# A change to a kernel

A Trainium2 kernel in Tile. Each change is traced through the code before it is run; then its result is given, and at the end why.

## The kernel

This version passes the check below. Parts that the changes do not touch are left out, as marked.

~~~python
import math
from contextlib import ExitStack
import numpy as np
import concourse.bass as bass
import concourse.tile as tile
from concourse import mybir
from concourse._compat import with_exitstack
from concourse.masks import make_identity
F32 = mybir.dt.float32
F32R = mybir.dt.float32r
I32 = mybir.dt.int32
U32 = mybir.dt.uint32
# ... lines 13 to 17 left out
P = 128
S = 2048
D = 128
NT = S // P
CW = 512
NC = S // CW
TC = CW // P
E = 8
NH = 16
HD = 8
NG = 4
NEG = -1.0e30
NK = 32
KD = 64
NP = NK // 2
KLEN = 2304
KPAD = P - 1
XT = (S - 1) // P
WTN = 516
@with_exitstack
# ... lines 38 to 48 stand in the diff
        loads[turn["load"] % 3].dma_start(out=t, in_=src)
        turn["load"] += 1
        return t
    def evac(dst, src):
        if turn["evac"] % 2:
            nc.scalar.copy(dst, src)
        else:
            nc.vector.tensor_copy(dst, src)
        turn["evac"] += 1
# ... lines 58 to 63 left out
    def transpose(dst, src):
        pin(nc.tensor.transpose(dst, src, ident))
# ... lines 66 to 93 left out
    before = const.tile([P, P], F32, name="before")
# ... lines 95 to 99 left out
    iota_xi = const.tile([P, XT], I32, name="iota_xi")
    nc.gpsimd.iota(iota_xi, pattern=[[1, XT]], base=0, channel_multiplier=0)
    iota_x = const.tile([P, XT], F32, name="iota_x")
# ... lines 103 to 111 left out
    for c in range(NC):
# ... lines 113 to 131 left out
    def layernorm_chunk(src, dst, c):
        stats = small.tile([P, TC, 6], F32, tag="ln_stats", name="ln_stats")
        mv = small.tile([P, TC, 2], F32, tag="ln_mv", name="ln_mv")
        for t in range(TC):
            nc.vector.bn_stats(stats[:, t, :], src[:, c * TC + t, :])
            nc.vector.bn_aggr(mv[:, t, :], stats[:, t, :])
        rstd = inv_sqrt(small, mv[:, :, 1], [P, TC], "ln")
        for t in range(TC):
            nc.vector.tensor_scalar(
                dst[:, c * TC + t, :], src[:, c * TC + t, :],
                mv[:, t, 0:1], rstd[:, t : t + 1], ALU.subtract, ALU.mult,
            )
    def layernorm(src, dst):
        for c in range(NC):
            layernorm_chunk(src, dst, c)
    def transposed(psum, src, dst):
        for c in range(NC):
            ps = psum.tile([P, CW], F32, tag="tp", name="tp")
            for t in range(TC):
                nc.tensor.transpose(ps[:, t * P : (t + 1) * P], src[:, c * TC + t, :], ident)
            evac(dst[:, c * CW : (c + 1) * CW], ps)
    def normed(psum, want_natural=False):
        xn = act.tile([P, NT, D], F32, tag="xn", name="xn")
        layernorm(x, xn)
        xnT = act.tile([P, S], F32, tag="xnT", name="xnT")
        transposed(psum, xn, xnT)
        return xn, xnT
    def bias_rows(dst, row, n):
        mm(dst, ones[0:1, :], row.unsqueeze(1).to_broadcast([1, n, row.shape[1]]), stop=False)
# ... lines 161 to 163 left out
    def project_to_x(psum, lhsT, weight, row, scale):
        for c in range(NC):
            ps = psum.tile([P, TC, D], F32, tag="tp", name="proj")
# ... lines 167 to 173 left out
    def top2(pool, logits):
        NT = logits.shape[1]
# ... lines 176 to 179 left out
        def wide(v):
            return v.unsqueeze(2).to_broadcast([P, NT, E])
        idx = iota.unsqueeze(1).to_broadcast([P, NT, E])
        idx8 = iota8.unsqueeze(1).to_broadcast([P, NT, E])
# ... lines 184 to 192 left out
        rest = t3("rest")
        nc.vector.scalar_tensor_tensor(rest, oh1, NEG, logits, ALU.mult, ALU.add)
        m2, i2, oh2 = first_max(rest, "2")
# ... lines 196 to 203 left out
    def l0_ffn(w):
        with tc.tile_pool(name="l0f_ps", bufs=2, space=PSUM) as psum:
            _, xnT = normed(psum)
            project_to_x(psum, xnT, w["weff"], w["l0_b"], 0.5)
    def l0_weights(pool):
        w = {n: load(pool, n) for n in ("l0_WT", "l0_VT", "l0_CT", "l0_b", "qk", "ov")}
        with tc.tile_pool(name="l0w_ps", bufs=1, space=PSUM) as psum:
            ps = psum.tile([P, D], F32, name="weff_ps")
            mm(ps, w["l0_VT"], w["l0_CT"])
            w["weff"] = pool.tile([P, D], F32, name="weff")
            nc.vector.tensor_tensor(w["weff"], ps, w["l0_WT"], ALU.add)
        return w
    def l0_attn(w):
        scale = 1.0 / math.sqrt(D)
        half = S // 2
        with ExitStack() as es:
            sb1 = es.enter_context(tc.tile_pool(name="l0a1", bufs=1))
            sb = es.enter_context(tc.tile_pool(name="l0a", bufs=2))
            zT = sb1.tile([P, S], F32, name="zT")
            v = sb1.tile([P, NT, D], F32, name="v")
            with tc.tile_pool(name="l0a_pre", bufs=2, space=PSUM) as psum:
                _, xnT = normed(psum)
                for c in range(NC):
                    ps = psum.tile([P, CW], F32, tag="tp", name="z_ps")
                    mm(ps, w["qk"], xnT[:, c * CW : (c + 1) * CW])
                    evac(zT[:, c * CW : (c + 1) * CW], ps)
                    pv = psum.tile([P, TC, D], F32, tag="pv", name="v_ps")
                    for t in range(TC):
                        i = c * TC + t
                        mm(pv[:, t, :], xnT[:, i * P : (i + 1) * P], w["ov"])
                    evac(v[:, c * TC : (c + 1) * TC, :], pv)
            ps_s = es.enter_context(tc.tile_pool(name="l0a_s", bufs=3, space=PSUM))
            ps_1 = es.enter_context(tc.tile_pool(name="l0a_1", bufs=1, space=PSUM))
            for i in range(NT):
                n = (i + 1) * P
                nh = (n + half - 1) // half
                pr = sb.tile([P, S], F32, tag="pr", name="pr")
                mx = small.tile([P, 2], F32, tag="a_mx", name="a_mx")
                den = small.tile([P, 2], F32, tag="a_den", name="a_den")
                parts = []
                for h in range(nh):
                    wd = min(half, n - h * half)
                    sc = ps_s.tile([P, half], F32, tag="sc", name="sc")
                    for k0 in range(0, wd, CW):
                        kw = min(CW, wd - k0)
                        mm(sc[:, k0 : k0 + kw], zT[:, i * P : (i + 1) * P],
                           xnT[:, h * half + k0 : h * half + k0 + kw])
# ... lines 251 to 255 left out
                    parts.append((sc, wd))
# ... lines 257 to 259 left out
                for h, (sc, wd) in enumerate(parts):
# ... lines 261 to 267 left out
                prT = sb.tile([P, S], F32, tag="prT", name="prT")
                for k0 in range(0, i + 1, TC):
# ... lines 270 to 275 left out
                    evac(prT[:, k0 * P : (k0 + kn) * P], pt[:, : kn * P])
# ... lines 277 to 280 left out
    def krylov(kd):
        with ExitStack() as es:
            sb = es.enter_context(tc.tile_pool(name="kr", bufs=1))
# ... lines 284 to 286 left out
            shift, aT, bT, cT = (load(sb, n) for n in ("shift", "aT", "bT", "cT"))
            blk = sb.tile([P, P], F32, name="blk")
            nc.vector.memset(blk, 0.0)
            nc.vector.memset(blk[0:KD, 0:KD], 1.0)
            nc.vector.memset(blk[KD:P, KD:P], 1.0)
# ... lines 292 to 307 left out
            nc.vector.tensor_copy(A, shift.unsqueeze(1).to_broadcast([P, NP, P]))
            nc.vector.tensor_copy(A[0:KD, :, KD - 1], an[0:KD, :])
            nc.vector.tensor_copy(A[KD:P, :, P - 1], an[KD:P, :])
            AT = mats.tile([P, NP, P], F32, tag="AT", name="AT")
            for q in range(0, NP, TC):
# ... lines 313 to 315 left out
                evac(AT[:, q : q + TC, :], ps)
            L = sb.tile([P, NP, KD], F32, name="L")
            nc.vector.tensor_copy(L[:, :, 0], cT)
            NR = S // KD
            R = sb.tile([P, NP, NR], F32, name="R")
            nc.vector.tensor_copy(R[:, :, 0], bT)
            def grow(vecs, mat, n):
# ... lines 323 to 325 left out
                evac(vecs[:, :, n : 2 * n], ps)
            def squared(lhsT, rhs, tag):
                new = mats.tile([P, NP, P], F32, tag=tag, name=tag)
                for q in range(0, NP, TC):
# ... lines 330 to 332 left out
                    evac(new[:, q : q + TC, :], ps)
                return new
            power = 1
            while True:
                if power < KD:
                    grow(L, A, power)
                else:
                    grow(R, AT, power // KD)
                power *= 2
                if power == S:
                    break
                A2 = squared(AT, A, "A") if 2 * power < S else None
                AT = squared(A, AT, "AT")
                A = A2
            Rb = sb.tile([P, NP, KD], F32, name="Rb")
            nc.vector.memset(Rb, 0.0)
            nc.vector.tensor_copy(Rb[0:KD, :, 0:NR], R[0:KD, :, :])
            nc.vector.tensor_copy(Rb[KD:P, :, NR : 2 * NR], R[KD:P, :, :])
            kk = sb.tile([P, NP // 2, KD], F32, name="kk")
            ps = ps_m.tile([P, NP // 2, KD], F32, tag="km", name="kk_ps")
            for p in range(NP):
                r0 = (p % 2) * KD
                mm(ps[r0 : r0 + KD, p // 2, :], Rb[:, p, :], L[:, p, :])
            nc.vector.tensor_copy(kk, ps)
            zero = sb.tile([NK, KPAD], F32, name="zero")
            nc.vector.memset(zero, 0.0)
            nc.sync.dma_start(out=kd[:, 0:KPAD], in_=zero)
            rows = kd.rearrange("(q s) m -> s q m", s=4)
            for s in range(4):
                nc.sync.dma_start(
                    out=rows[s][:, KPAD : KPAD + S].rearrange("q (j i) -> j q i", i=KD),
                    in_=kk[s * NR : (s + 1) * NR, :, :],
                )
    def l1_conv(kd):
        HP = 8
        DH = D // NK
        with ExitStack() as es:
            sb1 = es.enter_context(tc.tile_pool(name="cv1", bufs=1))
            sb = es.enter_context(tc.tile_pool(name="cv", bufs=4))
            psum = es.enter_context(tc.tile_pool(name="cv_ps", bufs=2, space=PSUM))
            xn = act.tile([P, NT, D], F32, tag="xn", name="xn")
            layernorm(x, xn)
            rev = sb1.tile([P, NT, D], F32, name="rev")
            for c in range(NC):
                ps = psum.tile([P, TC, D], F32, tag="rv", name="rev_ps")
                mm(ps, anti, xn[:, c * TC : (c + 1) * TC, :])
                evac(rev[:, c * TC : (c + 1) * TC, :], ps)
            for hg in range(NK // HP):
                py = psum.tile([P, NT, HP * DH], F32, tag="py", name="py")
                for hh in range(HP):
                    h = hg * HP + hh
                    tz = sb.tile([P, S], F32, tag="tz", name="tz")
                    loads[h % 2].dma_start(
                        out=tz,
                        in_=bass.AP(tensor=kd.tensor, offset=kd.offset + h * KLEN, ap=[[1, P], [1, S]]),
# ... lines 388 to 394 left out
    def l1_ffn(w):
        HB = 2
        with ExitStack() as es:
            sb1 = es.enter_context(tc.tile_pool(name="m1", bufs=1))
            sb = es.enter_context(tc.tile_pool(name="m", bufs=3))
            psum = es.enter_context(tc.tile_pool(name="m_ps", bufs=2, space=PSUM))
            _, xnT = normed(psum)
            pl = psum.tile([P, NT, E], F32, tag="tp", name="pl")
            for i in range(NT):
                mm(pl[:, i, :], xnT[:, i * P : (i + 1) * P], w["l1_gT"])
            logits = sb1.tile([P, NT, E], F32, name="logits")
            nc.vector.tensor_copy(logits, pl)
            (p1, _, oh1), (p2, _, oh2) = top2(sb1, logits)
            gate = sb1.tile([P, NT, E], F32, name="gate")
            g2 = sb1.tile([P, NT, E], F32, name="g2")
            nc.vector.tensor_tensor(gate, oh1, p1.unsqueeze(2).to_broadcast([P, NT, E]), ALU.mult)
            nc.vector.tensor_tensor(g2, oh2, p2.unsqueeze(2).to_broadcast([P, NT, E]), ALU.mult)
            nc.vector.tensor_tensor(gate, gate, g2, ALU.add)
            nc.vector.tensor_scalar_mul(gate, gate, 0.5)
            for c in range(NC):
                xc = xnT[:, c * CW : (c + 1) * CW]
                for e in range(E):
                    hid = sb.tile([P, HB, CW], F32, tag="hid", name="hid")
                    for hb in range(HB):
                        p_1 = psum.tile([P, CW], F32, tag="h1", name="h1")
                        p_2 = psum.tile([P, CW], F32, tag="h2", name="h2")
                        mm(p_1, w["l1_w12T"][:, e, hb * P : (hb + 1) * P], xc)
                        mm(p_2, w["l1_w12T"][:, e, (HB + hb) * P : (HB + hb + 1) * P], xc)
# ... lines 423 to 425 left out
                    for t in range(TC):
                        for hb in range(HB):
                            mm(po[:, t, :], hid[:, hb, t * P : (t + 1) * P], w["l1_w3T"][:, e, hb, :],
# ... lines 429 to 434 left out
    def l2_weights(pool):
        w = {}
        with tc.tile_pool(name="l2i", bufs=1) as tmp:
            for n in ("l2_wgT", "l2_wuT", "l2_wdT"):
                wi = load(tmp, n, dtype=I32)
                w[n] = pool.tile(list(wi.shape), F32, tag=n, name=n)
                nc.vector.tensor_copy(w[n], wi)
                nc.vector.tensor_scalar_mul(w[n], w[n], float(np.float32(1.0 / 127.0)))
        return w
    def l2_ffn(w):
        HB = 3
        with ExitStack() as es:
            sb = es.enter_context(tc.tile_pool(name="f2", bufs=2))
            psum = es.enter_context(tc.tile_pool(name="f2_ps", bufs=2, space=PSUM))
            _, xnT = normed(psum)
            for c in range(NC):
                xc = xnT[:, c * CW : (c + 1) * CW]
                hid = sb.tile([P, HB, CW], F32, tag="hid", name="hid")
                for hb in range(HB):
                    pg = psum.tile([P, CW], F32, tag="pg", name="pg")
                    pu = psum.tile([P, CW], F32, tag="pu", name="pu")
                    mm(pg, w["l2_wgT"][:, hb * P : (hb + 1) * P], xc)
                    mm(pu, w["l2_wuT"][:, hb * P : (hb + 1) * P], xc)
                    nc.scalar.activation(hid[:, hb, :], pg, AF.Silu)
                    nc.vector.tensor_tensor(hid[:, hb, :], hid[:, hb, :], pu, ALU.mult)
                po = psum.tile([P, TC, D], F32, tag="po", name="po")
                for t in range(TC):
                    for hb in range(HB):
                        mm(po[:, t, :], hid[:, hb, t * P : (t + 1) * P], w["l2_wdT"][:, hb, :],
                           start=hb == 0, stop=hb == HB - 1)
                add_to_x(c, po, 0.5)
    def split_rows(pool, tag):
        hi = pool.tile([P, CW], F32R, tag=tag + "_hi", name=tag + "_hi")
        lo = pool.tile([P, CW], F32R, tag=tag + "_lo", name=tag + "_lo")
        return hi, lo
    def heads_attention(es, psum, project, v_of, causal, exp_scale, finish):
# ... lines 471 to 522 stand in the diff
        def score(u, t, kc, p):
            qc, g = u
            qp, mx = queries[u]
            diag = causal and kc == qc
            wd = (t + 1) * P if diag else CW
            sc = ps_s.tile([P, 2, CW], F32, tag="sc", name="sn")
            for j in range(2):
                r = slice(j * KD, (j + 1) * KD)
                mm(sc[:, j, :wd], qp[r, p, t * P : (t + 1) * P],
                   kp[r, 2 * g + p, kc * CW : kc * CW + wd])
            if diag:
                nc.vector.tensor_tensor(
                    sc[:, :, wd - P : wd], sc[:, :, wd - P : wd],
                    mask_qk.unsqueeze(1).to_broadcast([P, 2, P]), ALU.add,
                )
            nc.vector.tensor_reduce(mx[:, t, 2 * p : 2 * p + 2, kc], sc[:, :, :wd], AX.X, ALU.max)
        def maxima(u):
            qc, g = u
            qp, mx = queries[u]
            nk = qc + 1 if causal else NC
            m = small.tile([P, TC, 4], F32, tag="h_m", name="h_m")
            nc.vector.tensor_reduce(m, mx[:, :, :, :nk], AX.X, ALU.max, negate=True)
# ... lines 545 to 550 left out
            pt = psum.tile([8, CW], F32, tag="tp", name="mt_ps")
# ... lines 552 to 556 left out
            nc.scalar.copy(mT, pt)
            for s in range(4):
                r = (s % 2) * KD + KR
                nc.sync.dma_start(
                    out=qp[r : r + 2, s // 2, :].bitcast(F32), in_=mT[2 * s : 2 * s + 2, :].bitcast(F32)
# ... lines 562 to 564 left out
        def weight(u, kb, p):
            qc, g = u
            qp, _ = queries[u]
            diag = causal and kb >= qc * TC
            off = (kb - qc * TC) * P if diag else 0
            tiles = []
            for j in range(2):
                sc = psum.tile([P, CW], F32, tag="tp", name="st")
                r = slice(j * KD, (j + 1) * KD)
                mm(sc[:, off:], kp[r, 2 * g + p, kb * P : (kb + 1) * P], qp[r, p, off:])
                tiles.append(sc)
            for sc in tiles:
# ... lines 577 to 582 left out
                weighted.setdefault((u, kb), []).append(pr)
        def accumulate(u, kb):
            qc, g = u
            nkb = (qc + 1) * TC if causal else NT
            off = (kb - qc * TC) * P if causal and kb >= qc * TC else 0
# ... lines 588 to 590 left out
            for s, pr in enumerate(weighted.pop((u, kb))):
                v0 = (4 * g + s) * HV
                mm(av[s * 32 : (s + 1) * 32, off:], va_flat[:, kb, v0 : v0 + 32],
# ... lines 594 to 596 left out
        def close(u):
            qc, g = u
            if g == 0:
                contexts[qc] = sp.tile([P, TC, D], F32, tag="ctx_c", name="ctx_c")
            ot = small.tile([P, CW], F32, tag="h_ot", name="h_ot")
            nc.scalar.copy(ot, outs.pop(u))
            yield 1
            pt = psum.tile([P, TC, P], F32, tag="tp", name="ot_ps")
# ... lines 605 to 608 left out
            nc.vector.reciprocal(rd, pt4[:, :, :, HD])
            nc.vector.tensor_tensor(
                contexts[qc][:, :, g * 32 : (g + 1) * 32].rearrange("p t (s d) -> p t s d", d=HD),
                pt4[:, :, :, 0:HD], rd.unsqueeze(3).to_broadcast([P, TC, 4, HD]), ALU.mult,
            )
            if g == NG - 1:
                yield 1
                ctx_c = contexts.pop(qc)
                ps = psum.tile([P, CW], F32, tag="tp", name="ctx_tp")
                for t in range(TC):
                    transpose(ps[:, t * P : (t + 1) * P], ctx_c[:, t, :])
                ctxT = sp.tile([P, CW], F32, tag="ctxT", name="ctxT")
# ... lines 621 to 631 stand in the diff
        ready = {}
        last = None
        def run(tasks):
            for _, task in tasks:
                after = next(task, None)
# ... lines 637 to 643 stand in the diff
            w = weights[nw] if nw < len(weights) else None
            if w and ready.get(w[0], n + 1) > n:
                w = None
            if s and units.index(s[0]) > units.index(weights[nw][0]) + 2:
                s = None
            if s and s[1:] == (0, 0):
                k = units.index(s[0]) + 1
                if k < len(units):
                    begin(units[k])
# ... lines 653 to 667 left out
            if s and (ns == len(scores) or scores[ns][0] != s[0]):
# ... lines 669 to 672 left out
    def rope_attention(pre, wp, causal):
        with ExitStack() as es:
            sb1 = es.enter_context(tc.tile_pool(name=pre + "1", bufs=1))
            sb = es.enter_context(tc.tile_pool(name=pre + "2", bufs=2))
            psum = es.enter_context(tc.tile_pool(name=pre + "_ps", bufs=3, space=PSUM))
            _, xnT = normed(psum)
            cols = wp[pre + "_bcol"]
            tables = {}
            def table(name, c):
                if (name, c) not in tables:
                    t = sb.tile([P, CW], F32, tag=name, name=name)
                    nc.scalar.dma_start(out=t, in_=a[f"{pre}_{name}"][:, c * CW : (c + 1) * CW])
                    tables[name, c] = t
                return tables[name, c]
            def project(which, c, hi, lo):
                sl = slice(c * CW, (c + 1) * CW)
                n = 0 if which == "q" else 2
                halves = []
                for half, name in (("A", "cos"), ("B", "sin")):
                    ps = psum.tile([P, CW], F32, tag="tp", name="pj")
                    mm(ps, wp[f"{pre}_{which}{half}"], xnT[:, sl])
                    t = sb.tile([P, CW], F32, tag="rot", name="rot")
                    nc.vector.scalar_tensor_tensor(
                        t, ps, cols[:, n : n + 1], table(name, c), ALU.add, ALU.mult
                    )
                    halves.append(t)
                    n += 1
                nc.gpsimd.tensor_tensor(halves[0], halves[0], halves[1], ALU.add)
                nc.scalar.copy(hi, halves[0])
                nc.gpsimd.tensor_tensor(lo, halves[0], hi.bitcast(F32), ALU.subtract)
            def v_of(c):
                ps = psum.tile([P, TC, D], F32, tag="tp", name="v_ps")
                bias_rows(ps, wp[pre + "_bv"], TC)
                for t in range(TC):
                    i = c * TC + t
                    mm(ps[:, t, :], xnT[:, i * P : (i + 1) * P], wp[pre + "_v"],
# ... lines 709 to 712 left out
                ps = psum.tile([P, TC, D], F32, tag="tp", name="proj")
# ... lines 714 to 718 left out
            heads_attention(es, psum, project, v_of, causal, 1.0 / math.sqrt(HD), finish)
    def rope_weights(pool, pre):
        names = ("qA", "qB", "kA", "kB", "bcol", "v", "bv", "o", "bo")
        return {f"{pre}_{n}": load(pool, f"{pre}_{n}") for n in names}
    def l3_block(w):
        with ExitStack() as blk:
            keep = blk.enter_context(tc.tile_pool(name="b3", bufs=1))
            y = keep.tile([P, NT, D], F32, name="y")
            with ExitStack() as es:
                sb1 = es.enter_context(tc.tile_pool(name="b3a", bufs=1))
                sb = es.enter_context(tc.tile_pool(name="b3b", bufs=2))
                psum = es.enter_context(tc.tile_pool(name="b3_ps", bufs=3, space=PSUM))
                src, srcT = normed(psum)
                def project(which, c, hi, lo):
                    ps = psum.tile([P, CW], F32, tag="tp", name=which + "_ps")
                    mm(ps, w["b3_" + which], srcT[:, c * CW : (c + 1) * CW])
                    full = sb.tile([P, CW], F32, tag="full", name="full")
                    nc.vector.tensor_copy(full, ps)
                    if which == "q":
                        ps = psum.tile([P, CW], F32, tag="tp", name="t_ps")
                        mm(ps, w["b3_sw"], full)
                        sg = sb.tile([P, CW], F32, tag="sg", name="sg")
                        nc.scalar.activation(sg, ps, AF.Tanh, scale=0.5)
                        nc.vector.scalar_tensor_tensor(full, sg, 1.0, full, ALU.add, ALU.mult)
                    nc.scalar.copy(hi, full)
                    nc.gpsimd.tensor_tensor(lo, full, hi.bitcast(F32), ALU.subtract)
                def v_of(c):
                    ps = psum.tile([P, TC, D], F32, tag="tp", name="v_ps")
# ... lines 747 to 750 left out
                def finish(c, ctxT):
                    ps = psum.tile([P, CW], F32, tag="tp", name="g_ps")
# ... lines 753 to 758 left out
                    ps = psum.tile([P, TC, D], F32, tag="tp", name="o_ps")
                    for t in range(TC):
                        mm(ps[:, t, :], sg[:, t * P : (t + 1) * P], w["b3_o"])
                    ts_ = slice(c * TC, (c + 1) * TC)
                    nc.vector.tensor_tensor(y[:, ts_, :], src[:, ts_, :], ps, ALU.add)
                heads_attention(es, psum, project, v_of, False, 1.0 / math.sqrt(HD), finish)
            routed_experts(w, y)
    def routed_experts(w, y):
        with ExitStack() as es:
            sb1 = es.enter_context(tc.tile_pool(name="b3c", bufs=1))
            sb = es.enter_context(tc.tile_pool(name="b3d", bufs=2))
            fetch = es.enter_context(tc.tile_pool(name="b3f", bufs=6))
            psum = es.enter_context(tc.tile_pool(name="b3e_ps", bufs=4, space=PSUM))
            ps_h = es.enter_context(tc.tile_pool(name="b3h_ps", bufs=3, space=PSUM))
            ps_o = es.enter_context(tc.tile_pool(name="b3o_ps", bufs=1, space=PSUM))
            F = 256
            FB = F // P
            def bc(row, n):
                return row.unsqueeze(1).to_broadcast([P, n, row.shape[1]])
# ... lines 778 to 784 stand in the diff
            rw = sb1.tile([P, NT], F32, name="rw")
# ... lines 786 to 794 stand in the diff
                layernorm_chunk(y, xx, c)
                nc.vector.tensor_tensor(xc, xc, bc(w["b3_n1g"], TC), ALU.mult)
                nc.vector.tensor_tensor(xc, xc, bc(w["b3_n1b"], TC), ALU.add)
                ps = psum.tile([P, CW], F32, tag="tp", name="xx_tp")
                for t in range(TC):
                    transpose(ps[:, t * P : (t + 1) * P], xx[:, c * TC + t, :])
                xT = sb.tile([P, CW], F32, tag="xT", name="xT")
                nc.scalar.copy(xT, ps)
# ... lines 803 to 808 left out
                wsum = sb.tile([P, TC], F32, tag="wsum", name="wsum")
                nc.vector.tensor_tensor(wsum, p1, p2, ALU.add)
                nc.vector.tensor_tensor(chosen[:, ts_], i1, i2, ALU.max)
                nc.vector.tensor_tensor(oh[:, ts_, :], col(chosen[:, ts_]), bc(iota, TC), ALU.is_equal)
                pr = psum.tile([P, 2, TC, E], F32, tag="tp", name="rank_ps")
                mm(pr[:, 0, :, :], before, oh[:, ts_, :])
                mm(pr[:, 1, :, :], ones, oh[:, ts_, :])
# ... lines 816 to 819 left out
                nc.vector.tensor_tensor(r3, pr[:, 0, :, :], count[:, ts_, :], ALU.add)
                nc.vector.tensor_tensor(r3, r3, oh[:, ts_, :], ALU.mult)
                nc.vector.tensor_reduce(rank[:, ts_], r3, AX.X, ALU.add)
                row = sb.tile([P, TC], F32, tag="row", name="row")
                nc.vector.scalar_tensor_tensor(row, chosen[:, ts_], float(S), rank[:, ts_], ALU.mult, ALU.add)
                row_i = sb.tile([P, TC], U32, tag="row_i", name="row_i")
                nc.vector.tensor_copy(row_i, row)
                for t in range(TC):
                    nc.gpsimd.indirect_dma_start(
                        xg[:, :], bass.IndirectOffsetOnAxis(ap=row_i[:, t : t + 1], axis=0),
                        xx[:, c * TC + t, :], None,
                    )
                r3 = sb.tile([P, TC, E], F32, tag="r3", name="r3")
                nc.vector.tensor_tensor(r3, oh[:, ts_, :], bc(w["b3_rs"], TC), ALU.mult)
# ... lines 834 to 840 stand in the diff
            nc.vector.tensor_scalar(n_i, count[:, NT, :], 1.0, -1.0, ALU.max, ALU.add)
            nc.vector.tensor_single_scalar(n_i, n_i, 7, op=ALU.logical_shift_right)
            extra = small_tile([P, E], "extra")
            nc.vector.tensor_copy(extra, n_i)
            ends = [small_tile([P, 4 + E], f"ends{k}") for k in range(2)]
# ... lines 846 to 848 left out
            for k, sh in enumerate((1, 2, 4)):
# ... lines 850 to 855 left out
            g3 = small_tile([P, XT, E], "g3")
            nc.vector.tensor_tensor(g3, col(iota_x), bc(end, XT), ALU.is_ge)
            te = small_tile([P, XT], "te")
            nc.vector.tensor_reduce(te, g3, AX.X, ALU.add)
            nc.vector.tensor_scalar_min(te, te, float(E - 1))
            w_row = small_tile([P, XT], "w_row")
            nc.vector.tensor_scalar(w_row, te, float(P), pidx, ALU.mult, ALU.add)
            w_row_i = small_tile([P, XT], "w_row_i", U32)
            nc.vector.tensor_copy(w_row_i, w_row)
            nc.vector.tensor_tensor(g3, col(te), bc(iota, XT), ALU.is_equal)
            nc.vector.tensor_tensor(g3, g3, bc(first, XT), ALU.mult)
            x_row = small_tile([P, XT], "x_row")
            nc.vector.tensor_reduce(x_row, g3, AX.X, ALU.add)
            nc.vector.tensor_tensor(x_row, iota_x, x_row, ALU.subtract)
            nc.vector.tensor_scalar(x_row, x_row, 1.0, float(P), ALU.add, ALU.mult)
            nc.vector.scalar_tensor_tensor(x_row, te, float(S), x_row, ALU.mult, ALU.add)
            nc.vector.tensor_scalar(x_row, x_row, pidx, None, ALU.add)
# ... lines 873 to 879 stand in the diff
            j3 = small_tile([P, NT, E], "j3")
            nc.vector.tensor_tensor(j3, oh, bc(jump, NT), ALU.mult)
            slot = small_tile([P, NT], "slot")
            nc.vector.tensor_reduce(slot, j3, AX.X, ALU.add)
            far = small_tile([P, NT], "far")
            nc.vector.tensor_scalar(far, rank, float(P), None, ALU.is_ge)
            nc.vector.tensor_tensor(slot, slot, far, ALU.mult)
            nc.vector.tensor_tensor(slot, slot, rank, ALU.add)
            nc.vector.scalar_tensor_tensor(slot, chosen, float(P), slot, ALU.mult, ALU.add)
# ... lines 889 to 905 stand in the diff
                    else:
                        nc.gpsimd.indirect_dma_start(
                            xt, None, xg[:, :],
                            bass.IndirectOffsetOnAxis(ap=x_row_i[:, s - E : s - E + 1], axis=0),
                        )
# ... lines 911 to 917 left out
                for k in range(n):
                    if k % 2 == 0:
                        phs.append(ps_h.tile([P, 2, F], F32, tag="ph", name="ph"))
                    ph = phs[-1][:, k % 2, :]
                    mm(ph, sels[k], b_1, stop=False)
# ... lines 923 to 925 left out
                    nc.vector.bn_aggr(mv[:, k, :], st)
                rs = inv_sqrt(sb, mv[:, :n, 1], [P, n], "rs")
                hn = sb.tile([P, TC, F], F32, tag="hn", name="hn")
                for k in range(n):
                    nc.vector.tensor_scalar(
# ... lines 931 to 937 stand in the diff
                        transpose(pt[:, k * P : (k + 1) * P], hn[:, k, fb * P : (fb + 1) * P])
                    for k in range(n):
                        g = 2 * F + fb
                        nc.scalar.activation(
                            hT[:, fb, k, :], pt[:, k * P : (k + 1) * P], AF.Gelu,
                            bias=wts[k][:, g + FB : g + FB + 1], scale=wts[k][:, g : g + 1],
                        )
                po = ps_o.tile([P, TC, D], F32, tag="po", name="po")
                for k in range(n):
                    mm(po[:, k, :], sels[k], b_2, stop=False)
                    for fb in range(FB):
                        mm(po[:, k, :], hT[:, fb, k, :], wts[k][:, F + fb * D : F + (fb + 1) * D],
                           start=False, stop=fb == FB - 1)
                og_s = sb.tile([P, TC, D], F32, tag="og_s", name="og_s")
                nc.vector.tensor_copy(og_s[:, :n, :], po[:, :n, :])
                nc.sync.dma_start(
# ... lines 954 to 960 stand in the diff
                        yg[:, t, :], None, og[:, :],
                        bass.IndirectOffsetOnAxis(ap=slot_i[:, i : i + 1], axis=0),
                    )
# ... lines 964 to 975 stand in the diff
        names = ("q", "k", "sw", "v", "g", "gb", "o", "mg")
        w = {f"b3_{n}": load(pool, f"b3_{n}") for n in names}
        nc.vector.tensor_scalar_mul(w["b3_gb"], w["b3_gb"], 0.5)
        for n in ("n1g", "n1b", "n2g", "n2b", "rs", "mgb"):
            row = a[f"b3_{n}"]
            w[f"b3_{n}"] = load(pool, f"b3_{n}", src=row.partition_broadcast(P))
        for n in ("n2g", "n2b"):
            nc.vector.tensor_scalar_mul(w[f"b3_{n}"], w[f"b3_{n}"], 0.5)
        with tc.tile_pool(name="b3bias", bufs=1) as tmp:
            for n in ("b1", "b2"):
                full = load(tmp, f"b3_{n}")
                t = pool.tile([2 * E, full.shape[1]], F32R, tag=f"b3_{n}s", name=f"b3_{n}s")
                lo = tmp.tile(list(full.shape), F32R, tag=f"lo_{n}", name=f"lo_{n}")
                nc.scalar.copy(t[0:E, :], full)
                nc.vector.tensor_tensor(lo, full, t[0:E, :].bitcast(F32), ALU.subtract)
                nc.sync.dma_start(out=t[E : 2 * E, :].bitcast(F32), in_=lo.bitcast(F32))
                w[f"b3_{n}s"] = t
        return w
    kd = dram.tile([NK, KLEN], F32, name="kd")
    xg = dram.tile([E * S, D], F32, name="xg")
    og = dram.tile([(E + XT) * P, D], F32, name="og")
    with tc.tile_pool(name="zero", bufs=1) as tmp:
        zero = tmp.tile([P, 2048], F32, name="zero")
        nc.vector.memset(zero, 0.0)
        for k in range(E):
# ... lines 1001 to 1027 stand in the diff
    for c in range(NC):
        loads[c % 2].dma_start(
            out=out[c * CW : (c + 1) * CW, :].rearrange("(t p) d -> p t d", p=P),
            in_=x[:, c * TC : (c + 1) * TC, :],
        )
def _ordered(w, order):
    w = np.asarray(w)
    return w.reshape(*w.shape[:-1], NH, HD)[..., order].reshape(w.shape)
def _rope_tables(ang):
    half = HD // 2
    cos = np.empty((NH, HD, S), np.float32)
    sin = np.empty((NH, HD, S), np.float32)
    cos[:, :half], cos[:, half:] = np.cos(ang).T, np.cos(ang).T
    sin[:, :half], sin[:, half:] = -np.sin(ang).T, np.sin(ang).T
    return cos.reshape(D, S), sin.reshape(D, S)
def _layout(i):
    f = np.float32
    half = HD // 2
    same = list(range(HD))
# ... lines 1047 to 1049 left out
    pos = np.arange(S, dtype=f)[:, None]
    inv2 = f(1.0) / f(10000.0) ** (np.arange(half, dtype=f) / f(half))
    inv3 = f(10000.0) ** (-np.arange(0, HD, 2, dtype=f) / f(HD))
    shift = np.zeros((P, P), f)
    for r in range(P):
        if r % KD:
            shift[r, r - 1] = 1.0
    r = {
        "x": i["L0_attn_input_data"].reshape(S, D),
# ... lines 1059 to 1065 left out
        "l1_gT": i["L1_ffn_gate_w"].T,
        "l1_w12T": i["L1_ffn_w12"].transpose(2, 0, 1),
        "l1_w3T": i["L1_ffn_w3"].reshape(E, D, 2, P).transpose(3, 0, 2, 1),
# ... lines 1069 to 1073 left out
    for pre, nm, t, oa, ob in (
        ("l2", "L2_attn", False, same, swap), ("l3", "L3_attn", True, odd_a, odd_b),
# ... lines 1076 to 1085 left out
    sw = np.zeros((NH, HD, NH, HD), f)
    for h in range(NH):
# ... lines 1088 to 1105 left out
def kernel(**inputs):
# ... lines 1107 to 1114 left out
    out = nc.dram_tensor("out_0", (S, D), F32, kind="ExternalOutput").ap()
# ... lines 1116 to 1118 left out
    return np.asarray(r.results[0]["out_0"]).reshape(1, S, D)
~~~

## The check

Each version is built for the chip and then run in the instruction-level simulator with its race detector on. The run must end, and the outputs must be finite and agree with the reference within bounds. A version can fail by a data race, a semaphore race, a deadlock, NaN or inf, wrong values, a read of memory that it has not written, or a refusal by the build. The simulator fills memory that was never written with NaN and refuses most reads of bytes that still belong to an earlier tile. Tile gives a tile its slot at its first write; tiles of one tag take their slots in the order in which the code first writes them, while other ready work may be reordered; a deadlock over slots is found when the kernel is built. The race detector takes semaphore waits and drains, with what follows from them, as order. Queue order serves between TensorE's matmuls and transposes, except in the row-tile case below; on another engine it does not order a compute instruction's write after an earlier compute instruction's read, whatever the distance. It also counts as data races, when nothing orders them, two engines on one PSUM bank and 32-partition quadrant, reads included; two matmuls from different row tiles of one tiling mode into one bank and quadrant; and two Pool instructions in which different Q7 cores both read or both write the same 16 partitions, the cores being counted from each operand's start partition. A wait on an engine's compute instruction covers its earlier compute instructions. Most reads of SBUF or PSUM bytes last written under another tensor's name are refused, padding included.

## Change 1, to the kernel above

~~~diff
--- before.py
+++ after.py
@@ -38,11 +38,11 @@
 def tile_macaron(ctx: ExitStack, tc: tile.TileContext, a: dict, out: bass.AP):
     nc = tc.nc
     const = ctx.enter_context(tc.tile_pool(name="const", bufs=1))
-    act = ctx.enter_context(tc.tile_pool(name="act", bufs=1))
+    act = None
     small = ctx.enter_context(tc.tile_pool(name="small", bufs=2))
     dram = ctx.enter_context(tc.tile_pool(name="dram", bufs=1, space=DRAM))
     loads = [nc.sync, nc.scalar, nc.gpsimd]
-    turn = {"load": 0, "evac": 0}
+    turn = {"load": 0, "evac": 0, "q": 0}
     def load(pool, name, dtype=F32, src=None):
         src = a[name] if src is None else src
         t = pool.tile(list(src.shape), dtype, tag="w_" + name, name="w_" + name)
@@ -471,52 +471,42 @@
         NPAIR = NH // 2
         KR = 4 * HD
         HV = HD + 1
-        kpool = es.enter_context(tc.tile_pool(name="hk", bufs=1))
-        qpool = es.enter_context(tc.tile_pool(name="hq", bufs=4))
         pp = es.enter_context(tc.tile_pool(name="pp", bufs=11))
         sp = es.enter_context(tc.tile_pool(name="hsp", bufs=2))
-        hv = es.enter_context(tc.tile_pool(name="hv", bufs=1))
         ps_s = es.enter_context(tc.tile_pool(name="hs", bufs=2, space=PSUM))
         ps_o = es.enter_context(tc.tile_pool(name="ho", bufs=1, space=PSUM))
-        kp = kpool.tile([P, NPAIR, S], F32R, name="kp")
-        for p in range(NPAIR):
+        va = va_flat[:, :, 0 : NH * HV].rearrange("p t (h r) -> p t h r", r=HV)
+        def send(which, c):
+            hi, lo = split_rows(sp, "sp")
+            project(which, c, hi, lo)
+            parts = (hi, lo, lo, hi) if which == "q" else (hi, lo)
+            d = (dq if which == "q" else dk)[c]
+            for n, src in enumerate(parts):
+                nc.sync.dma_start(out=d[:, n * HD : (n + 1) * HD, :], in_=src.bitcast(F32))
+        def rows_of(d, j):
+            return d.rearrange("(p j) r w -> j r p w", j=2)[j]
+        for c in range(NC):
+            send("k", c)
             for j in range(2):
-                r = j * KD + KR
-                nc.gpsimd.memset(kp[r : r + KD - KR, p, :].bitcast(F32), 0.0)
-                nc.gpsimd.memset(kp[r : r + 2, p, :].bitcast(F32), 1.0)
-        va_flat = hv.tile([P, NT, NH * HV + 32], F32, name="va")
-        nc.gpsimd.memset(va_flat, 1.0)
-        va = va_flat[:, :, 0 : NH * HV].rearrange("p t (h r) -> p t h r", r=HV)
-        q_parts, k_parts = [], []
-        for c in range(NC):
-            for parts, which in ((k_parts, "k"), (q_parts, "q")):
-                hi, lo = split_rows(sp, "sp")
-                project(which, c, hi, lo)
-                d = dram.tile([NH, 4, HD, CW], F32, tag=f"hd_{which}{c}", name=f"hd_{which}{c}")
-                for n in range(4):
-                    src = (hi, lo)[n // 2 if which == "q" else n % 2]
-                    nc.sync.dma_start(out=d[:, n, :, :], in_=src.bitcast(F32))
-                parts.append(d)
+                for n in range(2):
+                    r = j * KD + n * 2 * HD
+                    nc.sync.dma_start(
+                        out=kp[r : r + 2 * HD, :, c * CW : (c + 1) * CW].bitcast(F32), in_=rows_of(dk[c], j)
+                    )
+            if c == 0:
+                send("q", 0)
             pv = v_of(c)
             evac(va[:, c * TC : (c + 1) * TC, :, 0:HD], pv.rearrange("p t (h d) -> p t h d", d=HD))
-        def rows_of(d, j):
-            return d.rearrange("(p j) n d w -> j (n d) p w", j=2)[j]
-        for c in range(NC):
-            for j in range(2):
-                nc.sync.dma_start(
-                    out=kp[j * KD : j * KD + KR, :, c * CW : (c + 1) * CW].bitcast(F32),
-                    in_=rows_of(k_parts[c], j),
-                )
         units = [(qc, g) for qc in range(NC) for g in range(NG)]
         queries = {}
         def begin(u):
             qc, g = u
-            qp = qpool.tile([P, 2, CW], F32R, tag="qp", name="qp")
+            qp = qps[turn["q"] % len(qps)]
+            turn["q"] += 1
             for j in range(2):
-                nc.gpsimd.memset(qp[j * KD + KR : (j + 1) * KD, :, :].bitcast(F32), 0.0)
                 nc.sync.dma_start(
-                    out=qp[j * KD : j * KD + KR, :, :].bitcast(F32),
-                    in_=rows_of(q_parts[qc], j)[:, 2 * g : 2 * g + 2, :],
+                    out=qp[j * KD : j * KD + KR + 2, :, :].bitcast(F32),
+                    in_=rows_of(dq[qc], j)[:, 2 * g : 2 * g + 2, :],
                 )
             mx = small.tile([P, TC, 4, NC], F32, tag="h_mx", name="h_mx")
             queries[u] = qp, mx
@@ -621,11 +611,17 @@
                 nc.scalar.copy(ctxT, ps)
                 yield 1
                 yield from finish(qc, ctxT)
+        begin(units[0])
+        for c in range(1, NC):
+            send("q", c)
         scores, weights = [], []
         for u in units:
             nk = u[0] + 1 if causal else NC
             nkb = (u[0] + 1) * TC if causal else NT
-            scores += [(u, t, kc) for t in range(TC) for kc in range(nk)]
+            if u == units[0]:
+                scores += [(u, t, kc) for kc in range(nk) for t in range(TC)]
+            else:
+                scores += [(u, t, kc) for t in range(TC) for kc in range(nk)]
             weights += [(u, kb) for kb in range(nkb)]
         LAG = 4
         waiting = []
@@ -637,7 +633,6 @@
                 if after is not None:
                     waiting.append((n + after, task))
         order["pinned"] = True
-        begin(units[0])
         n = ns = nw = 0
         while nw < len(weights) or last or waiting:
             s = scores[ns] if ns < len(scores) else None
@@ -778,7 +773,6 @@
             def col(v, n=E):
                 return v.unsqueeze(2).to_broadcast([P, v.shape[1], n])
             xx = act.tile([P, NT, D], F32, tag="xn", name="xx")
-            u = sb1.tile([P, NT, D], F32, name="u")
             rank = sb1.tile([P, NT], F32, name="rank")
             chosen = sb1.tile([P, NT], F32, name="chosen")
             oh = sb1.tile([P, NT, E], F32, name="oh")
@@ -786,9 +780,7 @@
             count = sb1.tile([P, NT + 1, E], F32, name="count")
             nc.vector.memset(count[:, 0, :], 0.0)
             sel_1 = sb1.tile([2 * E, E + XT], F32, name="sel_1")
-            sel = sb1.tile([2 * E, E + XT, P], F32R, name="sel")
             nc.vector.tensor_scalar(sel_1[:, :E], iota[0 : 2 * E, :], pidx8[0 : 2 * E, :], None, ALU.is_equal)
-            nc.scalar.copy(sel[:, :E, :], sel_1[:, :E].unsqueeze(2).to_broadcast([2 * E, E, P]))
             for c in range(NC):
                 ts_ = slice(c * TC, (c + 1) * TC)
                 xc = xx[:, ts_, :]
@@ -834,7 +826,7 @@
                 nc.vector.tensor_reduce(rw[:, ts_], r3, AX.X, ALU.add)
                 nc.vector.tensor_tensor(rw[:, ts_], rw[:, ts_], wsum, ALU.mult)
                 nc.vector.tensor_scalar_add(wsum, wsum, 1.0)
-                nc.vector.tensor_tensor(u[:, ts_, :], xc, col(wsum, D), ALU.mult)
+                nc.vector.tensor_tensor(xc, xc, col(wsum, D), ALU.mult)
             def small_tile(shape, name, dtype=F32):
                 return sb1.tile(shape, dtype, name=name)
             n_i = small_tile([P, E], "n_i", I32)
@@ -873,7 +865,6 @@
             x_row_i = small_tile([P, XT], "x_row_i", U32)
             nc.vector.tensor_copy(x_row_i, x_row)
             nc.vector.tensor_scalar(sel_1[:, E:], te[0 : 2 * E, :], pidx8[0 : 2 * E, :], None, ALU.is_equal)
-            nc.scalar.copy(sel[:, E:, :], sel_1[:, E:].unsqueeze(2).to_broadcast([2 * E, XT, P]))
             jump = small_tile([P, E], "jump")
             nc.vector.tensor_scalar(jump, first, float(P), float(E * P - P), ALU.mult, ALU.add)
             nc.vector.scalar_tensor_tensor(jump, iota, -float(P), jump, ALU.mult, ALU.add)
@@ -889,17 +880,22 @@
             slot_i = small_tile([P, NT], "slot_i", U32)
             nc.vector.tensor_copy(slot_i, slot)
             b_1, b_2 = w["b3_b1s"], w["b3_b2s"]
+            hTs = act.tile([P, 2, FB, TC, P], F32, tag="xnT", name="hT")
             for s0 in range(0, E + XT, TC):
                 n = min(TC, E + XT - s0)
                 wts, sels, phs = [], [], []
                 mv = sb.tile([P, TC, 2], F32, tag="mv", name="mv")
+                sel = sb.tile([2 * E, TC, P], F32R, tag="sel", name="sel")
+                nc.scalar.copy(
+                    sel[:, :n, :], sel_1[:, s0 : s0 + n].unsqueeze(2).to_broadcast([2 * E, n, P])
+                )
                 pt = psum.tile([P, CW], F32, tag="tp", name="g_tp")
                 for k in range(n):
                     s = s0 + k
                     xt = fetch.tile([P, D], F32, tag="xt", name="xt")
                     wt = fetch.tile([P, WTN], F32, tag="wt", name="wt")
                     wts.append(wt)
-                    sels.append(sel[:, s, :])
+                    sels.append(sel[:, k, :])
                     if s < E:
                         loads[s % 2].dma_start(out=wt, in_=a["b3_wt"][s * P : (s + 1) * P, :])
                         loads[s % 2].dma_start(out=xt, in_=xg[s * S : s * S + P, :])
@@ -931,7 +927,7 @@
                         hn[:, k, :], phs[k // 2][:, k % 2, :], mv[:, k, 0:1], rs[:, k : k + 1],
                         ALU.subtract, ALU.mult,
                     )
-                hT = sb.tile([P, FB, TC, P], F32, tag="hT", name="hT")
+                hT = hTs[:, s0 // TC % 2, :, :, :]
                 for fb in range(FB):
                     pt = psum.tile([P, CW], F32, tag="tp", name="h_tp")
                     for k in range(n):
@@ -954,7 +950,7 @@
                     out=og[s0 * P : (s0 + n) * P, :].rearrange("(k p) d -> p k d", p=P), in_=og_s[:, :n, :]
                 )
             for c in range(NC):
-                yg = fetch.tile([P, TC, D], F32, tag="yg", name="yg", bufs=4)
+                yg = fetch.tile([P, TC, D], F32, tag="yg", name="yg", bufs=3)
                 for t in range(TC):
                     i = c * TC + t
                     nc.gpsimd.indirect_dma_start(
@@ -964,12 +960,12 @@
                 for t in range(TC):
                     i = c * TC + t
                     nc.vector.scalar_tensor_tensor(
-                        y[:, i, :], yg[:, t, :], rw[:, i : i + 1], u[:, i, :], ALU.mult, ALU.add
+                        y[:, i, :], yg[:, t, :], rw[:, i : i + 1], xx[:, i, :], ALU.mult, ALU.add
                     )
                 xs = x[:, c * TC : (c + 1) * TC, :]
                 nc.vector.tensor_tensor(xs, xs, bc(w["b3_n2b"], TC), ALU.add)
-                layernorm_chunk(y, u, c)
-                z = u[:, c * TC : (c + 1) * TC, :]
+                layernorm_chunk(y, y, c)
+                z = y[:, c * TC : (c + 1) * TC, :]
                 nc.vector.tensor_tensor(z, z, bc(w["b3_n2g"], TC), ALU.mult)
                 nc.vector.tensor_tensor(xs, xs, z, ALU.add)
     def l3_weights(pool):
@@ -1001,27 +997,58 @@
             loads[k % 2].dma_start(
                 out=xg[k * S : (k + 1) * S, :].rearrange("(p r) d -> p (r d)", p=P), in_=zero
             )
+    rest = dram.tile([KD, CW], F32, name="rest")
+    dk = [dram.tile([NH, 2 * HD, CW], F32, name=f"dk{c}") for c in range(NC)]
+    dq = [dram.tile([NH, 4 * HD + 2, CW], F32, name=f"dq{c}") for c in range(NC)]
+    with tc.tile_pool(name="zero2", bufs=1) as tmp:
+        zero = tmp.tile([KD, 2, CW], F32, name="zero2")
+        nc.vector.memset(zero, 0.0)
+        for c in range(NC):
+            nc.sync.dma_start(out=dq[c][:, 4 * HD :, :], in_=zero[0:NH, :, :])
+        nc.vector.memset(zero[0:2, 0, :], 1.0)
+        nc.sync.dma_start(out=rest, in_=zero[:, 0, :])
+    def head_buffers(pool):
+        kp = pool.tile([P, NH // 2, S], F32R, name="kp")
+        va_flat = pool.tile([P, NT, NH * (HD + 1) + 32], F32, name="va")
+        qps = [pool.tile([P, 2, CW], F32R, name=f"qp{k}") for k in range(4)]
+        n = KD - 4 * HD
+        for j in range(2):
+            r = slice(j * KD + 4 * HD, (j + 1) * KD)
+            for c in range(NC):
+                nc.sync.dma_start(
+                    out=kp[r, :, c * CW : (c + 1) * CW].bitcast(F32),
+                    in_=rest[0:n, :].unsqueeze(1).to_broadcast([n, NH // 2, CW]),
+                )
+            for qp in qps:
+                nc.sync.dma_start(
+                    out=qp[r, :, :].bitcast(F32), in_=rest[2 : n + 2, :].unsqueeze(1).to_broadcast([n, 2, CW])
+                )
+        nc.gpsimd.memset(va_flat, 1.0)
+        return kp, va_flat, qps
     w3p = ctx.enter_context(tc.tile_pool(name="w3p", bufs=1))
-    with tc.tile_pool(name="w2p", bufs=1) as w2p:
-        with tc.tile_pool(name="w1p", bufs=1) as w1p:
-            krylov(kd)
-            w1 = l0_weights(w1p)
-            for n in ("l1_gT", "l1_w12T", "l1_w3T"):
-                w1[n] = load(w1p, n)
-            w2 = l2_weights(w2p)
-            w2.update(rope_weights(w2p, "l2"))
-            w3 = l3_weights(w3p)
+    w2p = ctx.enter_context(tc.tile_pool(name="w2p", bufs=1))
+    with tc.tile_pool(name="w1p", bufs=1) as w1p:
+        w1 = l0_weights(w1p)
+        for n in ("l1_gT", "l1_w12T", "l1_w3T"):
+            w1[n] = load(w1p, n)
+        w2 = l2_weights(w2p)
+        w2.update(rope_weights(w2p, "l2"))
+        w3 = l3_weights(w3p)
+        w3.update(rope_weights(w3p, "l3"))
+        krylov(kd)
+        with tc.tile_pool(name="act1", bufs=1) as act:
             l0_ffn(w1)
             l0_attn(w1)
             l0_ffn(w1)
             l1_ffn(w1)
             l1_conv(kd)
             l1_ffn(w1)
-        l2_ffn(w2)
-        rope_attention("l2", w2, False)
-        l2_ffn(w2)
-    w3r = ctx.enter_context(tc.tile_pool(name="w3r", bufs=1))
-    w3.update(rope_weights(w3r, "l3"))
+    heads = ctx.enter_context(tc.tile_pool(name="heads", bufs=1))
+    kp, va_flat, qps = head_buffers(heads)
+    act = ctx.enter_context(tc.tile_pool(name="act2", bufs=1))
+    l2_ffn(w2)
+    rope_attention("l2", w2, False)
+    l2_ffn(w2)
     l3_block(w3)
     rope_attention("l3", w3, True)
     l3_block(w3)
~~~

### Trace

1. Hunks in order.
- Top: `act` becomes None and is rebound later; `turn["q"]` is added.
- `heads_attention`: pools hk, hq, hv go; `kp`, `va_flat`, `qps` come from outside. `send` writes `dk[c]` [16,16,512] as (hi, lo) and `dq[c]` [16,34,512] as (hi, lo, lo, hi). `kp` rows are loaded in two 16-row copies. `begin` rotates four fixed `qp` tiles and loads KR+2 = 34 rows.
- `begin(units[0])` moves up, sends of q chunks 1..3 follow it, and unit 0 scores run kc-major.
- `routed_experts`: `u` and the wide `sel` go; `xx` is scaled in place; `sel` is per group; `hT` is a half of `hTs` (pool act, tag "xnT"); `yg` bufs 3; layernorm of `y` runs in place.
- Tail: DRAM `rest`, `dk`, `dq`; `head_buffers`; pools w2p, heads, act2 live to the end; `krylov` follows all weight loads.

2. Is `act` valid at every use? Printed uses sit in nested functions, called only after `as act` or `act = ... "act2"` rebinds the closure variable. The allocation of `x` is in lines left out. The base wrote `act.tile(...)` for xn and xnT; if `x` also came from `act`, the diff would break it at trace time, and the printed lines do not show that.

3. Do the split products still add up? Old q rows: hi, hi, lo, lo; old k rows: hi, lo, hi, lo. New k: n=0 fills r..r+15 with (hi, lo), n=1 repeats it at r+16. With q = hi, lo, lo, hi the products are hh, ll, lh, hl, the same four terms. Rows for j=0: 0..15, 16..31; j=1: 64..79, 80..95. `rows_of(dk[c], j)` is [16, 8, 512], matching `kp[r:r+16, :, 512 columns]`. The store `d[:, n*8:(n+1)*8, :]` is [16, 8, 512] against a [128, 512] source, the element count of the old `d[:, n, :, :]`.

4. Who writes the padding rows? `dq[c][:, 32:, :]` [16,2,512] takes `zero[0:16]` before `memset(zero[0:2,0,:], 1.0)`; Tile tracks that write after read. `rest` holds ones in rows 0..1 and zeros in 2..63. With n = 32, `kp` rows 32..63 and 96..127 take `rest[0:32]`: two rows of ones, then zeros, over 4 chunks and 8 pairs. `qp` takes `rest[2:34]`, all zero. The step-0 dimension is on the DRAM source, and the Trainium skill, "DMA: Bandwidth & Descriptors", allows a source to repeat while each destination element is named once. All 64 rows read by `qp[r, ...]` and `kp[r, ...]` are written.

5. Do stale maxima leak into scores? `maxima` writes rows 32..33 and 96..97 of `qp`. `begin` reloads 34 rows, the last two from the zero tail of `dq`, which `send` never touches (it writes rows 0..31). Shape: `rows_of(dq)[:, 2g:2g+2, :]` is [34, 2, 512], equal to the destination. Each unit starts clean.

6. Fixed tiles have no slot wait, so program order decides: is `qps[k % 4]` overwritten while unit k-4 still has untraced readers? `begin(units[k])` fires when scores start unit k-1. The guard `units.index(s[0]) > units.index(weights[nw][0]) + 2` drops `s` unless k-1 <= W+2, so k <= W+3, W being the unit of the next weight step. First reuse: k=4 needs W >= 1, so all weight steps of unit 0 have been passed. k=9 overwrites tile 1, unit 5's, with W >= 6. k=15 overwrites unit 11's with W >= 12. Printed readers of `qp` are `score` and `weight`; the calls at lines 653 to 667 are left out. Sixteen begins per call leave `turn["q"] % 4` at 0 for the next call. Earlier readers precede the DMA in trace order, giving a tracked write after read.

7. Is `dq[qc]` written before its read? `send("q", 0)` precedes `begin(units[0])`; sends 1..3 precede the main loop. Across the four attention calls `dk`, `dq`, `kp` are rewritten after the prior call's reads in trace order. `va` columns 0..7 of each head are rewritten; the ones column and the 32-column tail stay from the single memset. The last slice v0 = 135 ends at 167 < 176.

8. kc-major order for unit 0: the first entry is still (0,0), so `begin(units[1])` fires once; each `mx[:, t, ., kc]` is written before `maxima`. In the causal call nk = 1 and both orders coincide. `tables` caching: cos/sin tiles of tag bufs=2 are now needed longer. Question: k for c=1,2,3 creates `table("cos", c)`, and q for c=1..3 reads them only afterwards in `send("q", c)`.

9. Follow this. Pool `sb` (pre+"2") has bufs=2, tag "cos". Writes in code order: cos0, cos1, cos2, cos3. cos0 is read by k0 and q0, then released. cos1 takes slot 1, cos2 takes cos0's slot. cos1 is held until q1's `scalar_tensor_tensor`, cos2 until q2's. cos3 needs a slot, so it waits on q1 or q2 projecting.

10. Can q1 run before k3? Reordering of ready work is allowed, except that tiles of one tag are first written in code order. q1's projection first writes `ps` of tag "tp" and `t` of tag "rot". Order of "rot" tiles: k0 A,B; q0 A,B; k1; k2; k3 A,B; q1 A,B. k3's A tile is written by `scalar_tensor_tensor(t, ps, cols, table("cos", 3), ...)`, which reads cos3. q1's A tile, the reader that would free cos1, comes after k3's "rot" tiles in that order. So cos3 waits on q1-A (or q2-A, later still), q1-A waits on k3-A's write, and k3-A waits on cos3. The cycle is closed; "sin" forms the same one. In the base, k and q of a chunk were adjacent, so at most two tables lived. Now cos1, cos2, cos3 must be live together in two slots.

11. The rest, briefly. In-place `xc` scaling follows the transposes and the scatter in trace order. `hTs` is 2·2·4·128·4 = 8192 bytes, the size of tag "xnT", whose prior tile `srcT` is finished by then. `sel` for the last group has n = 3 (23 = 5·4+3) and only `[:n]` is read. In-place layernorm reads stats first. `yg` with 3 slots is consumed per chunk. SBUF use grows through the persistent `heads` pool (kp 64 KiB, va 11 KiB, qp 16 KiB); weight shapes are left out, so the total cannot be formed.

12. Weighing: arithmetic, padding and the `qp` rotation close. The table tiles in `rope_attention("l2", ...)` form a slot cycle on every schedule, found at build. A space refusal is possible but not shown by the printed lines. The expected result is a deadlock over the "cos"/"sin" slots.

Verdict before the run: it deadlocks (chance of passing: 6 in 100).

### Result

The version deadlocked.

~~~text
DeadlockException: Deadlock detected!
Tile cos_5781 (needed by I-5782, InstDMACopy from kernel.py::679) is waiting for a slot of tag 'cos' (without tag= or offset=, a tile's tag is its name) of pool 'l22' (bufs=2); all of that tag's slots are held by cos_5721, cos_5751.
Tile sin_5787 (needed by I-5788, InstDMACopy from kernel.py::679) is waiting for a slot of tag 'sin' (without tag= or offset=, a tile's tag is its name) of pool 'l22' (bufs=2); all of that tag's slots are held by sin_5727, sin_5757.
Tile pj_5815 (needed by I-5816, InstMatmult from kernel.py::63) is waiting for a slot of tag 'tp' of pool 'l2_ps' (bufs=3); all of that tag's slots are held by pj_5778, pj_5784, pj_5811.
If the tiles on a line above must be live at the same time, raise bufs= for their tag or give some of them another tag.
  line 1143, in kernel: with tile.TileContext(nc) as tc:
~~~

## Trying a fix

Steps 9 and 10 found it: cos_5721, cos_5751 and cos_5781 are chunks 1 to 3, sin likewise; pj_5815 waiting is a consequence. The repair must end each table's life before k3 needs a slot; reloading for q adds no SBUF, unlike more `bufs`.

~~~diff
--- before.py
+++ after.py
@@ -675,9 +675,9 @@
             tables = {}
             def table(name, c):
-                if (name, c) not in tables:
+                if tables.get(name, (None, None))[0] != c:
                     t = sb.tile([P, CW], F32, tag=name, name=name)
                     nc.scalar.dma_start(out=t, in_=a[f"{pre}_{name}"][:, c * CW : (c + 1) * CW])
-                    tables[name, c] = t
-                return tables[name, c]
+                    tables[name] = c, t
+                return tables[name][1]
             def project(which, c, hi, lo):
                 sl = slice(c * CW, (c + 1) * CW)
~~~

Only the latest chunk of each table is kept: k0 and q0 still share one, and q1 to q3 load their own after k3. Every tile's readers now precede the next chunk's first write, so two slots suffice and the "rot" order closes no cycle. SBUF use is unchanged by the patch. The remaining risk is a fault the deadlock hid, such as a race; the printed lines show none. Chance of passing: 77 in 100.

The patched version passed the check.

The run confirms that the cycle is gone, and that no other fault the check looks for was hidden behind it; the patched version was not run on a chip. The patch cures the fault for the check. Ending each table's life before k3 needs a slot is this repair's way and not the only one: as the message says, more `bufs` for both tags would also let the three tables be live together, at the cost of SBUF; that was not run. It gives up sharing between k and q for chunks 1 to 3, so each `rope_attention` call issues six more table loads. The same function serves "l2" and "l3", so both are mended.

## Why change 1 failed

The rule that decides the case is Tile's: tiles of one tag are first written in the order in which the code writes them, so a reader that would free a slot and that first writes a tile itself (here of tag "rot") cannot move ahead of an earlier tile of that tag whose first write waits, through the table it reads, for that slot.

Before the change, k and q of one chunk were projected back to back. Each table's last reader therefore came before the next chunk's load, and two slots were enough.

On a chip. The build stops while the instructions are being ordered, so no program exists and nothing reaches a chip.

On a chip. The build stops while the instructions are being ordered, so no program exists and nothing reaches a chip.

The trace in hindsight. Step 10 decided it, after steps 8 and 9 counted three live tables against two slots. The message adds a "tp" wait that the trace did not list. The patched version differs from the failing one only in `table`, so its pass settles, for the check, the doubts on `x` and `act` (step 2), the `qp` rotation (step 6) and SBUF space (step 11). Those three steps rested partly on left-out lines.

To carry over. When a change separates two readers of a cached pool tile, list the tiles of that tag live at once against `bufs`, and check whether the reader that would free a slot must itself come after a use of the waiting tile, through data or through the write order of some tag.
